# A change to a kernel

A Trainium2 kernel in Tile. Each change is traced through the code before it is run; then its result is given, and at the end why.

## The inputs

From the reference program:

~~~python
kernel_name = 'mk_adj_resnorm_d2_adj_256_fabafa'
def setup_inputs(seed: int = 0):
    np.random.seed(seed)
    _w = jnp.asarray
    def _rec_inputs():
        import jax
        import jax.numpy as jnp
        _gk = jax.random.key(seed)
        x = -0.0002928 + 1 * jax.random.normal(jax.random.fold_in(_gk, 1), (16, 1024, 256), jnp.float32)
        _a = jax.random.bernoulli(jax.random.fold_in(_gk, 2), 0.03125, (1024, 1024))
        _a = jnp.logical_or(_a, jnp.swapaxes(_a, -1, -2))
        _a = jnp.logical_or(_a, jnp.eye(1024, dtype=bool))
        _af = _a.astype(jnp.float32)
        _af = _af * jax.random.uniform(jax.random.fold_in(_gk, 3), (1024, 1024), jnp.float32, 0.05, 5.06092)
        adj = _af
        return x, adj
    x, adj = _rec_inputs()
    def _L0_gnn_setup():
        import jax, jax.numpy as jnp
        import numpy as np
        HEADS = 4
        key = jax.random.key(seed)
        k1, k2, k3 = jax.random.split(key, 3)
        B, N, C = (16, 1024, 256)
        x = jax.random.normal(k1, (B, N, C), dtype=jnp.float32)
        para = jnp.ones((1, C, 32, 32), dtype=jnp.float32)
        adj = jax.random.normal(k2, (N, N), dtype=jnp.float32)
        kv_w = jax.random.normal(k3, (C, 2 * C), dtype=jnp.float32) * 0.02
        return {'x': x, 'para': para, 'adj': adj, 'kv_w': kv_w}
    _L0_gnn_all = _L0_gnn_setup()
    _L0_gnn_in = {k: v for k, v in _L0_gnn_all.items() if k in ('para', 'kv_w', )}
    del _L0_gnn_all
    def _L1_gnn_setup():
        import jax, jax.numpy as jnp
        import numpy as np
        EPS = 1e-05
        def _batchnorm(x, gamma, beta):
            mu = jnp.mean(x, axis=0)
            var = jnp.var(x, axis=0)
            return (x - mu) * jax.lax.rsqrt(var + EPS) * gamma + beta
        key = jax.random.key(seed)
        ks = jax.random.split(key, 4)
        b, n, d, h, o = (32, 2048, 256, 512, 256)
        features = jax.random.normal(ks[0], (b, n, d), dtype=jnp.float32)
        A = jax.random.uniform(ks[1], (n, n), dtype=jnp.float32)
        lim1 = float(np.sqrt(6.0 / (d + h)))
        W1 = jax.random.uniform(ks[2], (h, d), minval=-lim1, maxval=lim1, dtype=jnp.float32)
        b1 = jnp.zeros((h,), jnp.float32)
        lim2 = float(np.sqrt(6.0 / (h + o)))
        W2 = jax.random.uniform(ks[3], (o, h), minval=-lim2, maxval=lim2, dtype=jnp.float32)
        b2 = jnp.zeros((o,), jnp.float32)
        g1 = jnp.ones((h,), jnp.float32)
        be1 = jnp.zeros((h,), jnp.float32)
        g2 = jnp.ones((o,), jnp.float32)
        be2 = jnp.zeros((o,), jnp.float32)
        return {'features': features, 'A': A, 'W1': W1, 'b1': b1, 'g1': g1, 'be1': be1, 'W2': W2, 'b2': b2, 'g2': g2, 'be2': be2}
    _L1_gnn_all = _L1_gnn_setup()
    _L1_gnn_in = {k: v for k, v in _L1_gnn_all.items() if k in ('W1', 'b1', 'g1', 'be1', 'W2', 'b2', 'g2', 'be2', )}
    del _L1_gnn_all
    return {
        "x": x,
        "adj": adj,
        "L0_gnn_para": _L0_gnn_in["para"],
        "L0_gnn_kv_w": _L0_gnn_in["kv_w"],
        "L1_gnn_W1": _L1_gnn_in["W1"],
        "L1_gnn_b1": _L1_gnn_in["b1"],
        "L1_gnn_g1": _L1_gnn_in["g1"],
        "L1_gnn_be1": _L1_gnn_in["be1"],
        "L1_gnn_W2": _L1_gnn_in["W2"],
        "L1_gnn_b2": _L1_gnn_in["b2"],
        "L1_gnn_g2": _L1_gnn_in["g2"],
        "L1_gnn_be2": _L1_gnn_in["be2"],
    }
~~~

## The kernel

This version passes the check below. Parts that the changes do not touch are left out, as marked.

~~~python
import itertools
from contextlib import ExitStack
import numpy as np
import concourse.bass as bass
import concourse.tile as tile
from concourse import mybir
from concourse.masks import make_identity
from concourse._compat import with_exitstack
F32 = mybir.dt.float32
I32 = mybir.dt.int32
AF = mybir.ActivationFunctionType
ALU = mybir.AluOpType
# ... lines 13 to 15 left out
P = 128
HALF = 512
# ... lines 18 to 36 left out
):
    nc = tc.nc
    B, N, C = x.shape
    H = 4
    D = C // H
    NCH = N // P
    CC = C // P
# ... lines 44 to 49 left out
    ps_s = ctx.enter_context(tc.tile_pool(name="g_ps_s", bufs=2, space=PSUM))
# ... lines 51 to 53 left out
        return ps_s.tile([P, N], F32, tag="s", name=name)
    def tile_t(name):
        return ps_t.tile([P, HALF], F32, tag="t", name=name)
# ... lines 57 to 75 left out
        st = small.tile([P, NCH, 6], F32, tag="ln_st", name=f"st_{name}")
# ... lines 77 to 96 left out
    graph = ExitStack()
    adj_pool = graph.enter_context(tc.tile_pool(name="g_adj", bufs=1))
    adj_s = adj_pool.tile([P, NCH, N], F32, name="adj_s")
    with (
        tc.tile_pool(name="g_l0c", bufs=1) as l0c,
        tc.tile_pool(name="g_xp", bufs=3) as xp,
        tc.tile_pool(name="g_xTp", bufs=2) as xTp,
        tc.tile_pool(name="g_crp", bufs=1) as crp,
        tc.tile_pool(name="g_wgp", bufs=NCH) as wgp,
        tc.tile_pool(name="g_qkv", bufs=2) as qkv,
        tc.tile_pool(name="g_pp", bufs=3) as pp,
        tc.tile_pool(name="g_ptp", bufs=3) as ptp,
    ):
        para_s = l0c.tile([P, CC, N], F32, name="para_s")
        kvw_s = l0c.tile([P, CC, 2 * C], F32, name="kvw_s")
        st = {}
# ... lines 113 to 118 left out
        nc.sync.dma_start(kvw_s, kv_w.rearrange("(c p) k -> p c k", p=P))
        nc.sync.dma_start(para_s, para.rearrange("o (c p) i j -> p (o c) (i j)", p=P))
        load_columns()
        def prologue(b):
            s = st[b]
            xt = s["x"]
            steps = []
            def step(f, *a):
                steps.append((f, a))
            def begin():
                s["xT"] = xTp.tile([P, CC, N], F32, tag="xT", name=f"xT_{b}")
# ... lines 130 to 133 left out
            def transpose_x(c, half):
                pt = tile_t(f"pxT_{b}_{c}_{half}")
                for j in range(4):
                    nc.tensor.transpose(
                        pt[:, j * P : (j + 1) * P], xt[:, 4 * half + j, c * P : (c + 1) * P], ident
                    )
                nc.vector.tensor_copy(s["xT"][:, c, half * HALF : (half + 1) * HALF], pt)
            def row_means():
                ps = tile_s(f"pcr_{b}")
                for half in range(2):
                    hs = slice(half * HALF, (half + 1) * HALF)
                    for c in range(CC):
                        nc.tensor.matmul(
                            ps[:, hs], mean_w, s["xT"][:, c, hs], start=(c == 0), stop=(c == CC - 1)
                        )
                s["crow"] = crp.tile([P, N], F32, tag="crow", name=f"crow_{b}")
                nc.scalar.copy(s["crow"], ps)
            def weights(n):
                w = wgp.tile([P, N], F32, tag="wg", name=f"wg_{b}_{n}")
# ... lines 153 to 158 left out
            def graph_mm(c, part):
                if part == 0:
                    s["pg"] = tile_s(f"pg_{b}_{c}")
                    if c == 0:
                        s["qT"] = qkv.tile([P, CC, N], F32, tag="qT", name=f"qT_{b}")
                ps = s["pg"]
                for n in range(4 * part, 4 * part + 4):
                    for half in range(2):
                        hs = slice(half * HALF, (half + 1) * HALF)
# ... lines 168 to 171 left out
                if part == 1:
                    q = s["qT"][:, c, :]
# ... lines 174 to 177 left out
            def keys(kc):
                if kc == 0:
                    s["kT"] = qkv.tile([P, CC, N], F32, tag="kT", name=f"kT_{b}")
                ps = tile_s(f"pk_{b}_{kc}")
                for c in range(CC):
                    for half in range(2):
                        hs = slice(half * HALF, (half + 1) * HALF)
                        nc.tensor.matmul(
                            ps[:, hs], kvw_s[:, c, kc * P : (kc + 1) * P], s["xT"][:, c, hs],
                            start=(c == 0), stop=(c == CC - 1),
                        )
                nc.scalar.copy(s["kT"][:, kc, :], ps)
            def values(pair):
                if pair == 0:
                    s["v"] = qkv.tile([P, NCH, C], F32, tag="v", name=f"v_{b}")
                pt = tile_t(f"pv_{b}_{pair}")
                for j in range(2):
                    n = 2 * pair + j
                    for c in range(CC):
                        nc.tensor.matmul(
                            pt[:, j * C : (j + 1) * C], s["xT"][:, c, n * P : (n + 1) * P],
                            kvw_s[:, c, C : 2 * C], start=(c == 0), stop=(c == CC - 1),
                        )
                nc.vector.tensor_copy(
                    s["v"][:, 2 * pair : 2 * pair + 2, :].rearrange("p n c -> p (n c)"), pt
                )
            step(begin)
            for c in range(CC):
                for half in range(2):
                    step(transpose_x, c, half)
            step(row_means)
            for n in range(NCH):
                step(weights, n)
                if n % 2:
                    step(values, n // 2)
            for kc in range(CC):
                step(keys, kc)
            for c in range(CC):
                for part in range(2):
                    step(graph_mm, c, part)
            return steps
        units = [(b, h, n) for b in range(B) for h in range(H) for n in range(NCH)]
        A = {}
        def scores(i):
            b, h, n = units[i]
            r = slice((h % 2) * D, (h % 2) * D + D)
            qT, kT = st[b]["qT"], st[b]["kT"]
            ps = tile_s(f"ps_{i}")
            for half in range(2):
                hs = slice(half * HALF, (half + 1) * HALF)
                nc.tensor.matmul(
                    ps[:, hs], qT[r, h // 2, n * P : (n + 1) * P], kT[r, h // 2, hs],
# ... lines 230 to 239 left out
        def transpose_p(i):
            p = A[i]["p"]
            pT = ptp.tile([P, NCH, P], F32, tag="pT", name=f"pT_{i}")
            for half in range(2):
                pt = tile_t(f"ppT_{i}_{half}")
                for j in range(4):
                    m = 4 * half + j
                    nc.tensor.transpose(
                        pt[:, j * P : (j + 1) * P], p[:, m * P : (m + 1) * P], ident
                    )
                dst = pT[:, 4 * half : 4 * half + 4, :].rearrange("p a b -> p (a b)")
                if half == 0:
                    nc.vector.tensor_copy(dst, pt)
                else:
                    nc.scalar.copy(dst, pt)
            A[i]["pT"] = pT
        def outputs(i):
# ... lines 257 to 259 left out
            hs = slice(h * D, (h + 1) * D)
# ... lines 261 to 294 left out
    def transpose_weights(src, dst, rows, colsn, pool):
        t = pool.tile([P, rows // P, colsn], F32, name=f"wl_{rows}")
        nc.sync.dma_start(t, src.rearrange("(r p) c -> p r c", p=P))
        for c in range(colsn // P):
            pt = tile_t(f"pw_{rows}_{c}")
            for r in range(rows // P):
                nc.tensor.transpose(pt[:, r * P : (r + 1) * P], t[:, r, c * P : (c + 1) * P], ident)
            nc.vector.tensor_copy(dst[:, c, :], pt[:, :rows])
    bn1_st = const.tile([P, HC, 2 * B, 6], F32, name="bn1_st")
    bn2_st = const.tile([P, CC, 2 * B, 6], F32, name="bn2_st")
    with (
        tc.tile_pool(name="g_wl", bufs=1) as wl,
        tc.tile_pool(name="g_ah", bufs=1) as ah,
        tc.tile_pool(name="g_x1p", bufs=3) as x1p,
        tc.tile_pool(name="g_aggp", bufs=2) as aggp,
        tc.tile_pool(name="g_hp", bufs=2) as hp,
    ):
# ... lines 312 to 338 left out
        for m in range(NCH):
            for half in range(2):
                pt = tile_t(f"pah_{m}_{half}")
                for j in range(4):
                    nc.tensor.transpose(
                        pt[:, j * P : (j + 1) * P], adj_s[:, 4 * half + j, m * P : (m + 1) * P], ident
                    )
                nc.vector.tensor_scalar(
                    ahT[:, m, half * HALF : (half + 1) * HALF], pt, dinv[:, m : m + 1], None, ALU.mult
                )
        agg = {}
        def aggregate(b):
# ... lines 351 to 353 left out
            for c in range(CC):
                ps = tile_s(f"pagg_{b}_{c}")
                for m in range(NCH):
                    for half in range(2):
                        hs = slice(half * HALF, (half + 1) * HALF)
# ... lines 359 to 364 left out
        def linear1(b):
            t = agg.pop(b)
            ht = hp.tile([P, HC, N], F32, tag="h", name=f"hw_{b}")
            for k in range(HC):
                ps = tile_s(f"ph_{b}_{k}")
                for c in range(CC):
                    for half in range(2):
                        hs = slice(half * HALF, (half + 1) * HALF)
# ... lines 373 to 377 left out
                for half in range(2):
                    nc.vector.bn_stats(
                        bn1_st[:, k, 2 * b + half, :], ht[:, k, half * HALF : (half + 1) * HALF]
# ... lines 381 to 387 left out
    graph.close()
# ... lines 389 to 396 left out
    with tc.tile_pool(name="g_o2p", bufs=1) as o2p:
# ... lines 398 to 400 left out
        with tc.tile_pool(name="g_hl", bufs=3) as hl:
            mv1, sg1 = batchnorm_coeffs(bn1_st, cols["g1"], HC, "bn1")
            for b in range(B):
# ... lines 404 to 413 left out
                for c in range(CC):
                    ps = tile_s(f"po2_{b}_{c}")
                    for k in range(HC):
                        for half in range(2):
                            hs = slice(half * HALF, (half + 1) * HALF)
# ... lines 419 to 425 left out
                    for half in range(2):
                        nc.vector.bn_stats(
                            bn2_st[:, c, 2 * b + half, :],
                            o2T[b][:, c, half * HALF : (half + 1) * HALF],
                        )
        with tc.tile_pool(name="g_fin", bufs=4) as fin:
            mv2, sg2 = batchnorm_coeffs(bn2_st, cols["g2"], CC, "bn2")
            for b in range(B):
# ... lines 434 to 441 left out
                for pair in range(NCH // 2):
                    pt = tile_t(f"pf_{b}_{pair}")
                    for j in range(2):
                        n = 2 * pair + j
                        for c in range(CC):
                            nc.tensor.transpose(
                                pt[:, j * C + c * P : j * C + (c + 1) * P],
                                o2T[b][:, c, n * P : (n + 1) * P], ident,
                            )
                    xs = xt[:, 2 * pair : 2 * pair + 2, :].rearrange("p n c -> p (n c)")
                    nc.vector.tensor_add(xs, pt, xs)
# ... lines 453 to 472 left out
):
    nc = tc.nc
    B, N, C = x.shape
    H = 4
    D = C // H
    NCH = N // P
    CC = C // P
# ... lines 480 to 495 left out
    def tile_t(name):
        return psum["t"].tile([P, HALF], F32, tag="t", name=name)
    def tile_o(name):
        return psum["o"].tile([P, HALF], F32, tag="o", name=name)
# ... lines 500 to 504 left out
    den_d = [dram.tile([H, HALF], F32, tag=f"den_{g}", name=f"den_{g}") for g in range(2 * B)]
# ... lines 506 to 508 left out
    o_d = [
        dram.tile([NQ, SQ, HALF // SQ, SQ], F32, tag=f"o_{g}", name=f"o_{g}")
# ... lines 511 to 525 left out
        st = small.tile([P, NCH, 6], F32, tag="ln_st", name=f"st_{name}")
# ... lines 527 to 537 left out
        st = small.tile([P, NCH, 6], F32, tag="ln_st", name=f"st_{name}")
# ... lines 539 to 557 left out
    def products(name, bank, out, mm, temps, bias):
# ... lines 559 to 565 left out
        def p1():
            t["a"] = bank(f"a_{name}")
            mm(1, t["a"], True)
            t["p1"] = temps("p1", name)
            nc.scalar.copy(t["p1"], t["a"])
        def p6():
# ... lines 572 to 574 left out
            add(t["u2"], t["b"], t["p1"], up)
        def p2():
            mm(2, t["a"], False)
            if up is None:
                nc.scalar.copy(out[0], t["a"])
            else:
                nc.scalar.activation(out[0], t["a"], AF.Identity, bias=up)
        def p7():
            mm(7, t["b"], False)
            t["u3"] = temps("u3", name)
            add(t["u3"], t["b"], t["p1"], low)
        def p5():
# ... lines 587 to 589 left out
        def p4():
            mm(4, t["b"], False)
            add(out[2], t["b"], t["p1"], low)
        def p3():
            mm(3, t["c"], False)
            nc.vector.tensor_add(out[1], t["c"], t["u2"])
        return [p1, p6, p2, p7, p5, p4, p3]
# ... lines 597 to 606 left out
    H0, H1 = slice(0, HALF), slice(HALF, N)
    C0, C1 = slice(0, P), slice(P, C)
    M0, M1 = slice(0, NCH // 2), slice(NCH // 2, NCH)
# ... lines 610 to 619 left out
    graph = ExitStack()
    crp = graph.enter_context(tc.tile_pool(name="crp", bufs=1))
    wgp = graph.enter_context(tc.tile_pool(name="wgp", bufs=NCH))
    adjp = graph.enter_context(tc.tile_pool(name="adjp", bufs=1))
    xTp = graph.enter_context(tc.tile_pool(name="xTp", bufs=1))
# ... lines 625 to 627 left out
    with (
        tc.tile_pool(name="l0c", bufs=1) as l0c,
        tc.tile_pool(name="qkv", bufs=2) as qkv,
        tc.tile_pool(name="pp", bufs=4) as pp,
        tc.tile_pool(name="accp", bufs=2) as accp,
        tc.tile_pool(name="op", bufs=2) as op,
        tc.tile_pool(name="osp", bufs=1) as osp,
        tc.tile_pool(name="xsp", bufs=1) as xsp,
    ):
        adj_s = adjp.tile([P, NCH, N], F32, tag="adj", name="adj_s")
        para_s = pap.tile([P, CC, N], F32, tag="pa", name="para_s")
        kvw_s = l0c.tile([P, CC, 2 * C], F32, name="kvw_s")
        kvS = l0c.tile([P, 3, 2, P], F32, name="kvS")
        kvA = [
            [kvw_s[:, c, :].rearrange("p (t k q) -> p t k q", t=2, k=CC)[:, :, kc, :] for c in range(CC)]
            for kc in range(CC)
        ]
        def kv_weight_sums():
            (a11, a12), (a21, a22) = kvA
            s2, s3, s4 = (kvS[:, i] for i in range(3))
            nc.gpsimd.tensor_tensor(s3, a11, a21, ALU.subtract)
            nc.gpsimd.tensor_tensor(a21, a21, a22, ALU.add)
            nc.gpsimd.tensor_tensor(s2, a21, a11, ALU.subtract)
            nc.gpsimd.tensor_tensor(s4, a12, s2, ALU.subtract)
        st = {}
# ... lines 653 to 661 left out
        def load_squares(b, c):
            xs = st[b]["xS", c] = xsp.tile([P, N // SQ, SQ], F32, tag="xS", name=f"xS_{b}_{c}")
# ... lines 664 to 667 left out
        nc.sync.dma_start(kvw_s, kv_w.rearrange("(c p) k -> p c k", p=P))
# ... lines 669 to 682 left out
        def prologue(b):
            s = st[b]
            xt = s["x"]
            first, steps, side = [], [], []
            def step(f, *a):
                steps.append((f, a))
# ... lines 689 to 698 left out
            def transpose_x(c, half):
                if c == 0 and half == 0:
                    s["xT"] = xTp.tile([P, CC, N], F32, tag="xT", name=f"xT_{b}")
                pt = tile_t(f"pxT_{b}_{c}_{half}")
                for j in range(4):
                    nc.tensor.transpose(
                        pt[:, j * P : (j + 1) * P], xt[:, 4 * half + j, c * P : (c + 1) * P], ident
                    )
                nc.scalar.copy(s["xT"][:, c, half * HALF : (half + 1) * HALF], pt)
            def transpose_squares(c):
                if c == 0:
                    s["xT"] = xTp.tile([P, CC, N], F32, tag="xT", name=f"xT_{b}")
                nc.vector.transpose(
                    s["xT"][:, c, :], s["xS", c].rearrange("p j i -> p (j i)")
                )
            def weights_abs(n):
                w = wgp.tile([P, N], F32, tag="wg", name=f"wg_{b}_{n}")
# ... lines 716 to 732 left out
            def left_first():
# ... lines 734 to 742 left out
            def right(k):
# ... lines 744 to 751 left out
            def product(k, ps, start):
                S = s["S"]
                for i in KC:
                    left, right = {
                        1: (xt[:, i, C0], lo(i, H0)),
                        2: (xt[:, i + NCH // 2, C0], hi(i, H0)),
                        3: (S[:, 1, i], hi(i, H1)),
                        4: (xt[:, i + NCH // 2, C1], hi(i, H0)),
                        5: (S[:, 0, i], lo(i, H1)),
                        6: (S[:, 0, i], hi(i, H1)),
                        7: (S[:, 1, i], lo(i, H0)),
                    }[k]
                    nc.tensor.matmul(
                        ps, left, right, start=(start and i == 0), stop=(i == NCH // 2 - 1),
                        skip_group_check=True,
                    )
            def q_at(c, hs):
                return s["qT"][:, c, hs]
# ... lines 770 to 776 left out
            def p1():
                q_tile()
                pg["a"] = tile_t(f"pga_{b}")
                product(1, pg["a"], True)
                nc.scalar.copy(q_at(1, H0), pg["a"])
            def p3():
                pg["d"] = tile_t(f"pgd_{b}")
                product(3, pg["d"], True)
                nc.scalar.copy(q_at(0, H1), pg["d"])
            def p2():
                product(2, pg["a"], False)
                nc.vector.tensor_mul(q_at(0, H0), pg["a"], para_s[:, 0, H0])
                rectify(0, H0)
            def between(u):
                if u < 7:
                    right(u - 3)
                if u == 6:
                    nc.vector.tensor_add(q_at(0, H1), q_at(0, H1), q_at(1, H0))
                if u == 7:
                    left_third()
            def p6():
                pg["b"] = tile_t(f"pgb_{b}")
                product(6, pg["b"], True)
                nc.vector.tensor_add(q_at(0, H1), pg["b"], q_at(0, H1))
                left_last()
            def p7():
                product(7, pg["b"], False)
                nc.vector.tensor_add(q_at(1, H1), pg["b"], q_at(1, H0))
            def p5():
                pg["c"] = tile_t(f"pgc_{b}")
                product(5, pg["c"], True)
                for c in range(CC):
                    nc.vector.tensor_add(q_at(c, H1), pg["c"], q_at(c, H1))
                for c in range(CC):
                    weigh(c, H1)
            def p4():
                product(4, pg["b"], False)
                nc.vector.tensor_add(q_at(1, H0), pg["b"], q_at(1, H0))
                weigh(1, H0)
            def queries(c, hs, ps):
                q = s["qT"][:, c, hs]
                nc.vector.scalar_tensor_tensor(
                    q, ps, -scale, para_s[:, c, hs], op0=ALU.mult, op1=ALU.mult
                )
                nc.scalar.activation(q, q, AF.Relu)
            def graph_first(n):
# ... lines 823 to 829 stand in the diff
                            s["pg"][2 * c + half], xt[:, n, c * P : (c + 1) * P], s["wg", n][:, hs],
                            start=(n == 0), stop=(n == NCH - 1),
                        )
                if n == NCH - 1:
# ... lines 834 to 863 stand in the diff
                return s["qT"]
            kv = {}
            def kv_tiles():
                s["kT"] = qkv.tile([P, CC, N], F32, tag="kT", name=f"kT_{b}")
                s["v"] = qkv.tile([P, NCH, C], F32, tag="v", name=f"v_{b}")
                xT, T2 = s["xT"], q_tile()[:, 1, H1]
                kv["right"] = {
                    1: xT[:, 0, H0], 2: xT[:, 1, H0], 3: xT[:, 1, H1], 4: xT[:, 0, H1],
                    5: xT[:, 0, H1], 6: T2, 7: xT[:, 0, H0],
                }
                kv["left"] = {
                    1: kvA[0][0], 2: kvA[0][1], 3: kvS[:, 2], 4: kvA[1][1],
                    5: kvA[1][0], 6: kvS[:, 0], 7: kvS[:, 1],
                }
                for t in range(2):
                    for r in range(CC):
                        for half, hs in enumerate((H0, H1)):
                            kv["out", t, r, half] = (
                                s["v"][:, 4 * half : 4 * half + 4, r * P : (r + 1) * P] if t
                                else s["kT"][:, r, hs]
                            )
            def kv_sum(k):
                x11, x12, x21, x22 = (s["xT"][:, c, hs] for c in range(CC) for hs in (H0, H1))
                dst, one, two = {
                    1: (x12, x12, x11),
                    2: (q_tile()[:, 1, H1], x22, x12),
                    3: (x11, q_tile()[:, 1, H1], x11),
                    4: (x12, x21, q_tile()[:, 1, H1]),
                }[k]
                nc.vector.tensor_tensor(dst, one, two, ALU.subtract)
            def kv_mm(k, t, ps, start):
                left, right = kv["left"][k][:, t, :], kv["right"][k]
                if t == 0:
                    nc.tensor.matmul(ps, left, right, start=start, stop=True, skip_group_check=True)
                    return
                for n in range(4):
                    nc.tensor.matmul(
                        ps[:, n * P : (n + 1) * P], right[:, n * P : (n + 1) * P], left,
                        start=(start and n == 0), stop=(n == 3), skip_group_check=True,
                    )
            def kv_add(t, ps, dst, one):
                if t:
                    ps = ps.rearrange("p (n q) -> p n q", n=4)
                dst, one = kv["out", t, *dst], kv["out", t, *one]
                nc.vector.tensor_tensor(dst, ps, one, ALU.add)
            def kv_step(k, t):
                up0, up1, low0, low1 = (0, 0), (0, 1), (1, 0), (1, 1)
                if k == 1:
                    ps = tile_t(f"kva_{b}_{t}")
                    kv_mm(1, t, ps, True)
                    src = ps.rearrange("p (n q) -> p n q", n=4) if t else ps
                    nc.scalar.copy(kv["out", t, 0, 0], src)
                elif k == 6:
                    ps = tile_o(f"kvb_{b}_{t}")
                    kv_mm(6, t, ps, True)
                    kv_add(t, ps, low0, up0)
                elif k == 5:
                    ps = kv["c", t] = tile_s(f"kvc_{b}_{t}")[:, H0]
                    kv_mm(5, t, ps, True)
                    kv_add(t, ps, low1, low0)
                elif k == 7:
                    kv["d", t] = tile_t(f"kvd_{b}_{t}")
                    kv_mm(7, t, kv["d", t], True)
                    kv_add(t, kv["d", t], low1, low1)
                elif k == 3:
                    ps = kv["c", t]
                    kv_mm(3, t, ps, False)
                    kv_add(t, ps, up1, low0)
                elif k == 4:
                    kv_mm(4, t, kv["d", t], False)
                    kv_add(t, kv["d", t], low0, low0)
            def kv_last():
                ps = tile_s(f"kve_{b}")
                for t in range(2):
                    kv_mm(2, t, ps[:, (H0, H1)[t]], True)
                return [(kv_add, (t, ps[:, (H0, H1)[t]], (0, 0), (0, 0))) for t in range(2)]
            if b == 0:
                for i in range(2 * CC):
                    first.append((transpose_x, (i % 2, i // 2)))
                first.append((begin, ()))
# ... lines 944 to 952 stand in the diff
                for n in range(NCH):
                    side.append((weights_abs, (n,)))
                    side.append((weights_tanh, (n,)))
                    if n:
                        side.append((weights_adj, (n - 1,)))
                side.append((weights_adj, (NCH - 1,)))
            else:
                a, t, j = weights_abs, weights_tanh, weights_adj
                side += [(f, (n,)) for f, n in (
                    (a, 0), (t, 0), (a, 1), (j, 0), (t, 1), (a, 2), (t, 2), (a, 3),
# ... lines 963 to 973 stand in the diff
            (b, pr, qh, m) for b in range(B) for pr in range(PAIRS) for qh in range(2)
            for m in range(NCH)
        ]
        PER = PAIRS * 2 * NCH
        A = {}
        G = {}
        def scores(i):
            b, pr, qh, m = units[i]
            qT, kT = st[b]["qT"], st[b]["kT"]
            ps = tile_s(f"ps_{i}")
            for kh in range(2):
                for hd in range(2):
                    r = slice(hd * D, (hd + 1) * D)
                    ks = slice(m * P + kh * D, m * P + (kh + 1) * D)
                    nc.tensor.matmul(
                        ps[kh * D : (kh + 1) * D, hd * HALF : (hd + 1) * HALF], kT[r, pr, ks],
                        qT[r, pr, qh * HALF : (qh + 1) * HALF], start=True, stop=True,
                    )
            p = pp.tile([P, N], F32, tag="p", name=f"p_{i}")
            nc.scalar.activation(p, ps, AF.Exp)
            A[i] = p
        def outputs(i):
            b, pr, qh, m = units[i]
            s, p = st[b], A.pop(i)
            if m == 0:
                G[b, pr, qh] = {
                    "po": [tile_o(f"po_{i}_{kh}") for kh in range(2)],
                    "acc": accp.tile([P, N], F32, tag="acc", name=f"acc_{i}"),
                }
            g = G[b, pr, qh]
            for hd in range(2):
                h = 2 * pr + hd
                for kh in range(2):
                    r = slice(kh * D, (kh + 1) * D)
                    nc.tensor.matmul(
                        g["po"][kh][hd * D : (hd + 1) * D, :], s["v"][r, m, h * D : (h + 1) * D],
                        p[r, hd * HALF : (hd + 1) * HALF], start=(m == 0), stop=(m == NCH - 1),
# ... lines 1011 to 1020 left out
            if m == NCH - 1:
                k = (b * PAIRS + pr) * 2 + qh
                g["oT"] = op.tile([P, HALF], F32, tag="oT", name=f"oT_{k}")
                nc.scalar.copy(g["oT"], g["po"][0])
# ... lines 1025 to 1031 left out
        def squares(b, pr, qh):
            k = (b * PAIRS + pr) * 2 + qh
            oS = osp.tile([P, HALF], F32, tag="oS", name=f"oS_{k}")
# ... lines 1035 to 1044 left out
        def normalise(b, pr):
            k = b * PAIRS + pr
            last = k == B * PAIRS - 1
            den = tile_s("den_last")[:, H0] if last else tile_t(f"den_{k}")
            for i in range(4):
                nc.tensor.matmul(
                    den[i * 32 : (i + 1) * 32, :], ones[:, :32],
                    G[b, pr, i // 2]["acc"][:, (i % 2) * HALF : (i % 2 + 1) * HALF],
# ... lines 1053 to 1055 left out
            row = pool.tile([P, HALF], F32, tag=tag, name=f"drow_{k}")
            nc.scalar.copy(row, den)
            for i in range(4):
                nc.sync.dma_start(den_d[k][i : i + 1, :], row[i * 32 : i * 32 + 1, :])
            for qh in range(2):
                col = small.tile([P, 4, 2], F32, tag="dcol", name=f"dcol_{k}_{qh}")
# ... lines 1062 to 1067 left out
        def residual(b, pr, qh):
# ... lines 1069 to 1073 left out
            if pr == PAIRS - 1 and b < B - 2:
                o = g["o"].rearrange("p n q d -> p n (q d)")
                for n in range(4):
                    for h in range(2):
                        hs = slice(h * D, (h + 1) * D)
# ... lines 1079 to 1089 left out
            pt = tile_s(f"poT_{k}")[:, H0]
            for j in range(4):
                nc.tensor.transpose(
                    pt[:, j * P : (j + 1) * P], g["oT"][:, j * P : (j + 1) * P], ident
                )
            o = op.tile([P, 4, 2, D], F32, tag="o", name=f"o_{k}")
            nc.vector.tensor_mul(
                o, pt.rearrange("p (n h d) -> p n h d", h=2, d=D), r
# ... lines 1098 to 1103 left out
        def moments_x1(b, power, ns):
            s = st[b]
            xt, junk = s["x"], st[b + 2]["graph"]["q_tile"]()[:, 1, HALF + C :]
# ... lines 1107 to 1119 left out
            ns = slice(ns[0], ns[-1] + 1)
# ... lines 1121 to 1139 left out
        def run(fs, k):
            for f, a in fs[:k]:
                f(*a)
            del fs[:k]
# ... lines 1144 to 1148 left out
        def load_weights():
            t = xTp.tile([P, CC, N], F32, tag="xT", name="wl")
# ... lines 1151 to 1154 left out
        def transpose_weights(part):
            if part == 0:
# ... lines 1157 to 1159 left out
                for c in range(CC):
                    pt = tile_t(f"pw1_{c}")
                    for r in range(HC):
                        nc.tensor.transpose(
                            pt[:, r * P : (r + 1) * P], wl["w1"][:, r, c * P : (c + 1) * P], ident
                        )
                    nc.scalar.copy(wl["w1T"][:, c, :], pt)
                return
            for pair in range(HC // 2):
                pt = tile_t(f"pw2_{pair}")
                for j in range(2):
                    k = 2 * pair + j
                    for r in range(CC):
                        nc.tensor.transpose(
                            pt[:, j * C + r * P : j * C + (r + 1) * P],
                            wl["w2"][:, r, k * P : (k + 1) * P], ident,
                        )
                nc.scalar.copy(
                    wl["w2T"][:, 2 * pair : 2 * pair + 2, :].rearrange("p k c -> p (k c)"), pt
# ... lines 1179 to 1219 left out
        def adjacency_sums(i):
            if i == 0:
                aht["T"] = adjp.tile([P, 4, NCH // 2, HALF], F32, tag="adj", name="aT")
# ... lines 1223 to 1227 left out
        x1l = {}
        def load_x1l(b):
            x1l[b] = xp.tile([P, NCH, C], F32, tag="x", name=f"x1l_{b}")
            nc.sync.dma_start(x1l[b], x1_chunks[b])
        agg = {}
        def aggregate_first(m):
            if m == 0:
                agg[0] = xTp.tile([P, CC, N], F32, tag="xT", name="agg_0")
                agg["ps"] = [[tile(f"pagg_{i}") for i in range(2)] for tile in (tile_o, tile_t)]
            for c in (1, 0):
                for half, hs in enumerate((H0, H1)):
                    nc.tensor.matmul(
                        agg["ps"][c][half], x1l[0][:, m, c * P : (c + 1) * P], aht[m][:, hs],
                        start=(m == 0), stop=(m == NCH - 1),
                    )
            if m == NCH - 1:
                for c in (1, 0):
                    for half, hs in enumerate((H0, H1)):
                        nc.scalar.copy(agg[0][:, c, hs], agg["ps"][c][half])
        BURST = 2
        bursts = [range(i, i + BURST) for i in range(0, len(units), BURST)]
        PERB = PER // BURST
        with tc.manual_schedule(
            engines={
                mybir.EngineType.PE, mybir.EngineType.Activation, mybir.EngineType.DVE,
                mybir.EngineType.SP,
            }
        ):
            first, steps, side = prologue(0)
# ... lines 1257 to 1271 stand in the diff
                if n in (1, 5):
                    run(next_first, 1)
                if n == 5:
                    total(1)
                    total(2)
                if n == 1:
                    load_squares(1, 1)
                if n:
                    run(next_side, 3)
            tiles()
            for k in (1, 6, 5, 7, 3, 4):
                product(k, 0)
                product(k, 1)
                if k == 1:
                    total(3)
                elif k == 5:
                    total(4)
                run(next_side, 1 if k == 1 else 0)
            run(next_side, 99)
            full, sums, late = [], [], []
            rows_of = []
            def back(j):
                for i in bursts[j]:
                    outputs(i)
                b, pr, qh, m = units[bursts[j][-1]]
                if m == NCH - 1 and qh == 1:
                    sums.append((normalise, (b, pr)))
                    for q in range(2):
                        full.append((residual, (b, pr, q)))
# ... lines 1301 to 1330 left out
            for j in range(len(bursts)):
# ... lines 1332 to 1337 left out
                if u == 0:
                    steps, side = next_steps, next_side
# ... lines 1340 to 1361 left out
                elif u == 0:
                    if b == 0:
                        run(rows_of, 1)
                        run(side, 99)
                    else:
                        tiles, total, product, kv_last = st[b + 1]["graph"]["kv"]
                        tiles()
                        total(2)
                        for i, k in enumerate((1, 6, 5, 7, 3, 4)):
                            if i == 0:
                                run(side, 1)
                            product(k, 0)
                            product(k, 1)
                            if i == 0:
                                run(rows_of, 1)
                                run(side, 1)
                                total(3)
                            run(side, (1, 2, 2, 2, 1, 0)[i])
                            if i == 2:
                                total(4)
                elif u < 4:
                    if u == 1:
                        run(full, 2)
                    run(side, (None, 1, 2, 3)[u])
                    if u == 3:
                        st[b + 1]["graph"]["left_first"]()
                    if u > 1:
                        run(late, 1)
                elif u == 4:
                    gr = st[b + 1]["graph"]
                    p, kv_last = gr["p"], gr["kv"][3]
                    run(late, 1)
                    p[1]()
                    run(kv_last(), 2)
                    gr["right"](1)
# ... lines 1397 to 1399 left out
                elif u == 8:
                    gr = st[b + 1]["graph"]
# ... lines 1402 to 1410 left out
                    gr["right"](4)
                    p[5]()
                    p[4]()
                elif u < 8:
                    st[b + 1]["graph"]["between"](u)
                else:
# ... lines 1417 to 1427 left out
                    if u == 14 and b + 2 < B:
                        st[b + 2]["graph"]["kv"][1](1)
# ... lines 1430 to 1473 left out
    with (
        tc.tile_pool(name="ps4", bufs=4, space=PSUM) as ps4,
        tc.tile_pool(name="strt", bufs=1) as strt,
        tc.tile_pool(name="strs", bufs=2) as strs,
        tc.tile_pool(name="aggp", bufs=1) as aggp,
        tc.tile_pool(name="hp", bufs=2) as hp,
    ):
        banks = itertools.cycle(["s"] * 4 + ["t"] * 2 + ["o"] * 2)
        def bank(name):
            kind = next(banks)
            if kind == "s":
                return ps4.tile([P, HALF], F32, tag="bank", name=name)
            return {"t": tile_t, "o": tile_o}[kind](name)
        def temps(k):
            return lambda key, name: strt.tile([P, HALF], F32, tag=f"{key}{k}", name=f"{key}_{name}")
        bn1_st = strt.tile([P, HC, 2 * B, 6], F32, name="bn1_st")
        wS = strt.tile([P, 4, C], F32, name="wS")
        F0, F1 = slice(0, C), slice(C, FH)
# ... lines 1492 to 1499 left out
        def aggregate(b):
            pool, tag = (aggp, "agg") if b % 2 else (xTp, "xT")
            t = agg[b] = pool.tile([P, CC, N], F32, tag=tag, name=f"agg_{b}")
            xt, S, aT = x1l[b], x1S[b], aht["T"]
            def mm(k, ps, start):
                for i in range(NCH // 2):
                    lo, hi = aht[i], aht[i + NCH // 2]
                    left, right = {
# ... lines 1508 to 1515 left out
                    nc.tensor.matmul(
                        ps, left, right, start=(start and i == 0), stop=(i == NCH // 2 - 1),
# ... lines 1518 to 1521 left out
        def linear1(b):
            t = agg.pop(b)
            ht = hp.tile([P, HC, N], F32, tag="h", name=f"hw_{b}")
            tT = strs.tile([P, 4, HALF], F32, tag="tT", name=f"tT_{b}")
# ... lines 1526 to 1529 left out
            steps = []
            for g in range(2):
                up, low = g, 2 + g
                def mm(k, ps, start, g=g):
                    f0 = slice(g * P, (g + 1) * P)
                    f1 = slice(C + g * P, C + (g + 1) * P)
                    left, right = {
# ... lines 1537 to 1544 left out
                    nc.tensor.matmul(ps, left, right, start=start, stop=True, skip_group_check=True)
                places = ((up, H0, 0), (up, H1, 1), (low, H0, 0), (low, H1, 1))
                out = [ht[:, k, hs] for k, hs, _ in places]
                bias = (cols["b1"][:, up : up + 1], cols["b1"][:, low : low + 1])
                steps += products(f"h{b}_{g}", bank, out, mm, temps("h"), bias)
                def stats(places=places, out=out):
                    for (k, _, half), o in zip(places, out):
                        nc.vector.bn_stats(bn1_st[:, k, 2 * b + half, :], o)
                steps.append(stats)
            steps.append(lambda: nc.gpsimd.dma_start(h_d[b], ht))
            return steps
# ... lines 1556 to 1569 left out
        def run_linear(steps, k):
            while steps and k:
                name = steps[0].__name__
                steps.pop(0)()
                k -= name.startswith("p")
            while steps and not steps[0].__name__.startswith("p"):
                steps.pop(0)()
# ... lines 1577 to 1583 left out
        for b in range(1, B):
# ... lines 1585 to 1593 left out
            steps = aggregate(b)
            for i, step in enumerate(steps):
                step()
                if b > 1 or i > 0:
                    run_linear(lin, counts[b > 1][i])
                if i == len(steps) - 1 and b < B - 1:
# ... lines 1600 to 1617 left out
        for k in range(HC):
            ps = [bank(f"ph_{k}_{half}") for half in range(2)]
# ... lines 1620 to 1636 left out
    graph.close()
    part_psum = open_psum()
    with tc.tile_pool(name="hl", bufs=4) as hl, tc.tile_pool(name="o2p", bufs=1) as o2p:
# ... lines 1640 to 1651 left out
        def load_h(b):
            parts[b] = [hl.tile([P, 2, N], F32, tag="hl", name=f"hl_{b}_{i}") for i in range(2)]
# ... lines 1654 to 1658 left out
        K0, K1 = slice(0, HC // 2), slice(HC // 2, HC)
# ... lines 1660 to 1663 left out
        def second_sum(b, i):
            return o2T[B - 1][:, b % 2, i * HALF : (i + 1) * HALF]
# ... lines 1666 to 1675 left out
        def linear2_seven(b):
            X = parts[b]
            hs_of.pop(b)
            def mm(k, ps, start):
                for i in range(2):
                    left, right = {
# ... lines 1682 to 1689 left out
                    nc.tensor.matmul(
                        ps, left, right, start=(start and i == 0), stop=(i == 1),
                        skip_group_check=True,
                    )
            def bank(name):
                if name[0] == "c":
                    return tile_s(name)[:, H0]
                return {"a": tile_o, "b": tile_t}[name[0]](name)
            def temps(key, name):
                return out[{"p1": 2, "u2": 1, "u3": 3}[key]]
# ... lines 1700 to 1702 left out
        def statistics2(b, i):
            c, half = i // 2, i % 2
            nc.vector.bn_stats(
                bn2_st[:, c, 2 * b + half, :], o2T[b][:, c, half * HALF : (half + 1) * HALF]
# ... lines 1707 to 1711 left out
        for b in range(B):
            if b + 2 < B and b not in SEVEN:
                load_h(b + 2)
            if b in SEVEN:
# ... lines 1716 to 1718 left out
                p1, p6, p2, p7, p5, p4, p3 = linear2_seven(b)
                p1()
# ... lines 1721 to 1723 left out
                p6()
                run(rest, 1)
                p2()
# ... lines 1727 to 1730 left out
                p7()
# ... lines 1732 to 1737 left out
                p5()
                run(ahead, 1)
                p4()
                run(ahead, 2)
                p3()
# ... lines 1743 to 1752 left out
            pss = [tile_s(f"po2_{b}_{c}") for c in range(CC if b < B - 1 else CC - 1)]
# ... lines 1754 to 1797 left out
        with (
            tc.tile_pool(name="ps_held", bufs=2, space=PSUM) as ps_held,
            tc.tile_pool(name="ps_sum", bufs=2, space=PSUM) as ps_sum,
        ):
# ... lines 1802 to 1805 left out
            def held_bank(name):
                kind = next(places)
                if kind == "h":
                    return ps_held.tile([P, HALF], F32, tag="held", name=name)
                return {"t": tile_t, "o": tile_o}[kind](name)
            def back(b, pair, ps, cs=range(CC)):
                for c in cs:
                    for j in range(2):
                        nc.tensor.matmul(
                            ps[:, j * C + c * P : j * C + (c + 1) * P],
                            o2T[b][:, c, 2 * pair + j :: NCH], ident,
                            start=(j == c == 0), stop=(pair < 2), is_transpose=True,
                            skip_group_check=True,
                        )
                if pair > 1 and CC - 1 in cs:
                    nc.tensor.matmul(
                        ps, ident, xf[b][:, 2 * pair : 2 * pair + 2, :].rearrange("p n c -> p (n c)"),
                        start=False, stop=True, skip_group_check=True,
                    )
            def residual2(b):
# ... lines 1826 to 1828 left out
                pts = [ps_sum.tile([P, HALF], F32, tag="sum", name=f"pf_{b}_{pair}") for pair in range(2)]
                held[b] = [
                    held_bank(f"held_{b}_{i}") for i in range(2)
                ]
                pts += held[b]
                if b == 0:
                    for pair in range(4):
                        back(b, pair, pts[pair], (0,))
                for pair in range(2):
                    pt = pts[pair]
                    back(b, pair, pt, range(CC) if b else (1,))
                    xs = xt[:, 2 * pair : 2 * pair + 2, :].rearrange("p n c -> p (n c)")
                    nc.vector.tensor_add(xs, pt, xs)
                    for n in (2 * pair, 2 * pair + 1):
# ... lines 1843 to 1845 left out
                for pair in range(2, 4):
                    back(b, pair, pts[pair], range(CC) if b else (1,))
                    for j in range(2):
                        nc.vector.bn_stats(st[:, 2 * pair + j, :], pts[pair][:, j * C : (j + 1) * C])
# ... lines 1850 to 1852 left out
                return (coefficients(b, st, slice(0, NCH), pool),) * 2
            def coefficients(b, st, ns, pool):
                me, qe, mo, qo = (st[:, ns, k] for k in (1, 2, 4, 5))
                w = small.tile([P, 4, NCH], F32, tag="ln_w", name=f"w_l1_{b}_{ns.start}")
# ... lines 1857 to 1923 left out
def kernel_body(tc: tile.TileContext, *args):
    with tc.tile_pool(name="flag", bufs=1, space=DRAM) as flag:
# ... lines 1926 to 1954 left out
~~~

## The check

Each version is built for the chip and then run in the instruction-level simulator with its race detector on. The run must end, and the outputs must be finite and agree with the reference within bounds. A version can fail by a data race, a semaphore race, a deadlock, NaN or inf, wrong values, a read of memory that it has not written, or a refusal by the build. The simulator fills memory that was never written with NaN and refuses most reads of bytes that still belong to an earlier tile. Tile gives a tile its slot at its first write; tiles of one tag take their slots in the order in which the code first writes them, while other ready work may be reordered; a deadlock over slots is found when the kernel is built.

## Change 1, to the kernel above

~~~diff
--- before.py
+++ after.py
@@ -823,7 +823,7 @@
                 if n == 0:
                     both = tile_s("pg_0_0")
                     s["pg"] = [both[:, H0], both[:, H1], tile_o("pg_0_1_0"), tile_o("pg_0_1_1")]
-                    s["qT"] = qkv.tile([P, CC, N], F32, tag="qT", name="qT_0")
+                    q_tile()
                 for c in range(CC):
                     for half, hs in enumerate((H0, H1)):
                         nc.tensor.matmul(
@@ -834,30 +834,6 @@
                     for c in range(CC):
                         for half, hs in enumerate((H0, H1)):
                             queries(c, hs, s["pg"][2 * c + half])
-            def keys(kc, half):
-                if kc == 0 and half == 0:
-                    s["kT"] = qkv.tile([P, CC, N], F32, tag="kT", name=f"kT_{b}")
-                ps = tile_t(f"pk_{b}_{kc}_{half}")
-                hs = slice(half * HALF, (half + 1) * HALF)
-                for c in range(CC):
-                    nc.tensor.matmul(
-                        ps, kvw_s[:, c, kc * P : (kc + 1) * P], s["xT"][:, c, hs],
-                        start=(c == 0), stop=(c == CC - 1),
-                    )
-                nc.scalar.copy(s["kT"][:, kc, hs], ps)
-            def values(pair):
-                if pair == 0:
-                    s["v"] = qkv.tile([P, NCH, C], F32, tag="v", name=f"v_{b}")
-                pt = tile_t(f"pv_{b}_{pair}")
-                for j in range(2):
-                    n = 2 * pair + j
-                    for c in range(CC):
-                        nc.tensor.matmul(
-                            pt[:, j * C : (j + 1) * C], s["xT"][:, c, n * P : (n + 1) * P],
-                            kvw_s[:, c, C : 2 * C], start=(c == 0), stop=(c == CC - 1),
-                        )
-                copy = nc.scalar.copy if pair % 2 and b else nc.vector.tensor_copy
-                copy(s["v"][:, 2 * pair : 2 * pair + 2, :].rearrange("p n c -> p (n c)"), pt)
             def q_tile():
                 if "qT" not in s:
                     s["qT"] = qkv.tile([P, CC, N], F32, tag="qT", name=f"qT_{b}")
@@ -944,9 +920,6 @@
             else:
                 first.append((begin, ()))
                 first += [(transpose_squares, (c,)) for c in range(CC)]
-            for i in range(0 if b else 4):
-                step(values, i)
-                step(keys, i // 2, i % 2)
             for n in range(NCH if b == 0 else 0):
                 step(graph_first, n)
             if b < 2:
@@ -963,11 +936,10 @@
                     (t, 3), (j, 1), (a, 4), (t, 4), (a, 5), (t, 5), (a, 6), (t, 6), (a, 7), (t, 7),
                     (j, 2), (j, 3), (j, 4), (j, 5), (j, 6), (j, 7),
                 )]
-            if b:
-                s["graph"] = dict(
-                    between=between, p=(None, p1, p2, p3, p4, p5, p6, p7), right=right, left_first=left_first,
-                    kv=(kv_tiles, kv_sum, kv_step, kv_last), q_tile=q_tile,
-                )
+            s["graph"] = dict(
+                between=between, p=(None, p1, p2, p3, p4, p5, p6, p7), right=right, left_first=left_first,
+                kv=(kv_tiles, kv_sum, kv_step, kv_last), q_tile=q_tile,
+            )
             return first, steps, side
         PAIRS = H // 2
         units = [
@@ -1257,15 +1229,26 @@
             run(first, 5)
             load_rest()
             next_first, next_steps, next_side = prologue(1)
-            for i in range(8):
-                run(steps, 1)
-                if i > 3:
-                    run(side, 2)
-                if i == 6:
+            kv_weight_sums()
+            tiles, total, product, kv_last = st[0]["graph"]["kv"]
+            tiles()
+            total(1)
+            total(2)
+            product(1, 0)
+            product(1, 1)
+            total(3)
+            second = kv_last()
+            for k in (6, 5, 7, 3, 4):
+                product(k, 0)
+                product(k, 1)
+                run(second, 1)
+                if k == 5:
+                    total(4)
+                run(side, 2)
+                if k == 3:
                     run(next_first, 1)
                     load_squares(1, 0)
             run(side, 99)
-            kv_weight_sums()
             tiles, total, product, kv_last = st[1]["graph"]["kv"]
             for n in range(NCH):
                 run(steps, 1)
~~~

### Trace

1. Hunks in order.
 - `graph_first`: qT_0 now comes from `q_tile()` (pool `qkv`, tag "qT").
 - `keys` and `values` are deleted: direct K and V products for batch 0, tag "t" banks, kT_0, v_0.
 - The `step(values…)`/`step(keys…)` loop is deleted: 8 steps leave batch 0.
 - `s["graph"]` is set for every b, including 0.
 - Driver: `kv_weight_sums()` moves up. Batch 0 runs the seven-product scheme, with PSUM tags t, o and s, and interleaves `run(second, 1)`, `run(side, 2)` and batch 1's first step.

2. Names. `tiles()` is `kv_tiles`. It allocates kT_0 and v_0 and takes T2 from `q_tile()[:, 1, H1]`. `q_tile` tests `"qT" not in s`, so the later call in `graph_first` finds the same tile and allocates no second one. `graph_first` reads `s["qT"]` only through `queries` at n=7, which writes each quarter before `AF.Relu` reads it. `s["xT"]` exists: batch 0's `first` holds four `transpose_x` and `begin`, and `run(first, 5)` traces all five before the new block. This closes.

3. Weights. `kv_weight_sums` overwrites a21 in place (`a21, a21, a22, ALU.add`). Could a direct product still need the old a21? Its printed readers were `keys` and `values`, both deleted. The sums run once: the old call is removed and the new one added. The operands are SBUF, which GpSimd may access, and the left operands of products 1 to 7 are traced after the sums. No fault here.

4. Right-hand sums, with x11, x12, x21, x22 the quarters of xT_0.
 - total(1): x12 slot = x12−x11.
 - total(2): T2 = x22−x12+x11.
 - Product 1 reads x11, then total(3) makes the x11 slot x22−x12.
 - Product 2 reads x21, untouched.
 - Product 6 reads T2, and product 5 reads the x12 slot before total(4) replaces it.
 - Product 7 reads the new x11 slot, 3 reads x22, and 4 reads the x12 slot after total(4).
 All reads come on the right side of the overwrites.

5. Output sums. Product 1 gives up0=P1. Product 6 gives low0=P6+P1, read before `second` adds P2 to up0, since `run(second, 1)` follows both halves of product 6. Then low1=P5+low0, low1+=P7, up1=P5+P3+low0 and low0+=P7+P4. Product 3 reads low0 before product 4 changes it. The algebra is kept, and up0 ends as P1+P2.

6. Accumulation. kvc: product 5 has start True and product 3 start False; kvd: 7, then 4. For t=1, start is set only at n=0 and the other columns of that bank are overwritten, their bits having been cleared, as the Trainium skill's PSUM page states for `first_mm`. kve puts t=0 in its H0 bank and t=1 in its H1 bank, so the two starts do not meet.

7. Slots of the PSUM tags. The opening of these pools is left out. The sizes follow from printed use: an "s" tile is sliced to H0 and to H1 (`both[:, H0], both[:, H1]`), so it is N=1024 fp32, 4 KiB, 2 banks. `aggregate_first` holds two "t" and two "o" tiles at once, 4 banks. The skill's PSUM page gives 8 banks per partition, so 4 remain, which is at most 2 "s" slots.

8. Tag t: kva_0_0 and kva_0_1 are each released by their `nc.scalar.copy`; kvd_0_0 and kvd_0_1 follow at k=7. Tag o: kvb_0_0 and kvb_0_1 are released by product 6's adds. Both close within two slots.

9. Tag s. The first writes in code order are:
 - `second = kv_last()`: matmuls write kve_0, slot 1. It returns two `kv_add` calls, not yet traced.
 - k=6: tag o only. Then `run(second, 1)` traces the t=0 add on kve_0[:, H0].
 - k=5, `product(5, 0)`: `kv["c", 0] = tile_s(...)`, slot 2. It stays live until product 3.
 - k=5, `product(5, 1)`: kvc_0_1 is a third "s" tile. Slot 2 is held by kvc_0_0 and slot 1 by kve_0.
 Can slot 1 be free by then? kve_0 has one accessor left, the t=1 add on kve_0[:, H1]. That is traced by the `run(second, 1)` after `product(5, 1)`. A release waits on all accessors, so kvc_0_1 needs that add.

10. Can the t=1 add run early? It is `nc.vector.tensor_tensor`, and DVE and PE are both listed in `tc.manual_schedule(engines={...})`, so the written order is read as each engine's order. On DVE that order is: add for product (5,0), add for product (5,1), add t=1 on kve_0. The cycle:
 - matmul (5,1) waits for the release of kve_0;
 - the release waits for add t=1;
 - add t=1 stands behind the (5,1) add on VectorE, which the skill describes as a strict FIFO queue;
 - the (5,1) add waits for matmul (5,1).
 Nothing else frees a slot: kvc_0_0 waits for product 3, later on PE than (5,1).

11. Comparison with the other uses. For b≥1, `run(kv_last(), 2)` traces both adds at once, so kve is finished before the next "s" tile. The batch 1 loop has no kve live beside kvc. The split of `second` across k=6 and k=5 is what is new.

12. Remaining places. `steps` of batch 0 now holds 8 `graph_first`, consumed one per n by the later loop. `run(next_first, 1)` at k=3 runs only batch 1's `begin`, not `transpose_squares`, so xT_1 does not claim the single `xTp` slot before product 4 reads xT_0. `run(side, 2)` five times takes 10 of 24 side steps, and `run(side, 99)` the rest. The bodies of `begin` and the weight steps are left out.

13. Weighing. The values trace right and no unordered access was found. The slot cycle at product (5,1) is met on every schedule that keeps the written order of PE and DVE. The one reservation is that `manual_schedule` is read from its name and arguments. The forecast is a deadlock over the "s" slots, found when the kernel is built.

Verdict before the run: it deadlocks (chance of passing: 5 in 100).

### Result

The version deadlocked.

~~~text
DeadlockException: Deadlock detected!
Tile kvc_0_1_380 (needed by I-381, InstMatmult from kernel.py::876) is waiting for a slot of tag 's' of pool 'ps_s' (bufs=2); all of that tag's slots are held by kvc_0_0_377, kve_0_358.
If the tiles on a line above must be live at the same time, raise bufs= for their tag or give some of them another tag.
  line 1934, in kernel: with _tile.TileContext(nc) as tc:
~~~

## Trying a fix

Steps 9 and 10 found this fault. In the message, kvc_0_1_380 waits with its matmul I-381 for a slot of tag 's' (bufs=2), held by kvc_0_0_377 and kve_0_358. The repair must trace the second `kve_0` add before `product(5, 1)`, after product 6.

~~~diff
--- before.py
+++ after.py
@@ -1242,5 +1242,5 @@
                 product(k, 0)
                 product(k, 1)
-                run(second, 1)
+                run(second, 2)
                 if k == 5:
                     total(4)
~~~

Both adds on `kve_0` now follow both halves of product 6 and precede product 5. That frees its slot for `kvc_0_1`, while product 6 still reads P1 alone. Later calls find `second` empty, and `run` accepts that. Peak use of tag 's' is two slots. The remaining risk is a second fault behind the deadlock, in left-out bodies of `begin` or the weight steps, or in the race detector's view of batch 0. Chance of passing: 86 in 100.

The patched version passed the check.

The passing run confirms that the slot cycle is gone and that batch 0's values agree with the reference; the patched version was not run on a chip. The patch cures the fault and gives up only the spacing of the two `kve_0` adds over two trips. "The repair must trace" is too strong: calling `kv_last()` and running both of its adds after the loop would also keep `kve_0` from holding a slot beside the two `kvc` tiles. That form was not run. Later `kv_last()` calls already trace both adds together.

## Why change 1 failed

A tile gives its slot back after its last access. Under written engine order, that access must not stand on its engine behind an instruction that itself waits for the slot, directly or through another engine. In change 1 the t=1 add on `kve_0` stands on VectorE behind the add of product (5,1), which waits for the matmul that needs the slot. The slot count comes from the pool, and the order from `tc.manual_schedule` and the driver loop. Before the change, batch 0 used `keys` and `values`, whose tag 't' tiles were each copied out in the same step, so no deferred read held a slot.

On a chip. The build stops while the instructions are being ordered, so no program exists and nothing reaches a chip.

The trace in hindsight. The decisive steps are 9 and 10, and they hold: they name the third 's' tile, its holders and the late t=1 add.

Recounted: `run(first, 5)` covers four transposes and `begin`; batch 0's side list has 8+8+7+1 = 24 entries, of which five trips take 10.

Step 7 inferred at most two 's' slots from bank use, and the message settles bufs=2. Step 10 read `manual_schedule` from its name and arguments; the reported deadlock agrees with that reading, and so does the pass of the patched version, which moves only the t=1 add.

Step 11's comparison holds: the printed later use is `run(kv_last(), 2)`.

To carry over. When a change interleaves deferred reads of a tile with work that takes tiles of the same tag, and the engine order is kept as written, list the live tiles at each first write. Where they fill the slots, check that the last access of one to be freed neither depends on the instruction that needs its slot nor stands on its engine behind one that does.
